# A change to a kernel

A Trainium2 kernel in Tile for eight cores. Each change is traced through the code before it is run; then its result is given, and at the end why.

## The inputs

From the reference program:

~~~python
kernel_name = 'mk_seq_preln_d1_jaxref_r8_dd3721'
_drawn_inputs = setup_float32
def setup_float32(seed: int=0):
    np.random.seed(seed)
    _w = jnp.asarray
    def _L0_attn_setup():
        import jax, jax.numpy as jnp
        import numpy as np
        B, L, D_IN, D_OUT, H, WIN = (1, 256, 128, 128, 16, 64)
        D_H = D_OUT // H
        key = jax.random.key(0)
        ks = jax.random.split(key, 5)
        s = 0.02
        return {'x': jax.random.normal(ks[0], (B, L, D_IN), dtype=jnp.float32), 'Wq': jax.random.normal(ks[1], (D_IN, D_OUT), dtype=jnp.float32) * s, 'Wk': jax.random.normal(ks[2], (D_IN, D_OUT), dtype=jnp.float32) * s, 'Wv': jax.random.normal(ks[3], (D_IN, D_OUT), dtype=jnp.float32) * s, 'Wo': jax.random.normal(ks[4], (D_OUT, D_IN), dtype=jnp.float32) * s}
    _L0_attn_in = _L0_attn_setup()
    def _L0_ffn_setup():
        import jax, jax.numpy as jnp
        import numpy as np
        TOP_K = 2
        CAPACITY_FACTOR = 1.0
        key = jax.random.key(0)
        ks = jax.random.split(key, 4)
        sl, bs, hs, ffn, E = (256, 8, 128, 512, 8)
        x = jax.random.normal(ks[0], (sl, bs, hs), dtype=jnp.float32)
        w_router = jax.random.normal(ks[1], (hs, E), dtype=jnp.float32) * 0.02
        w1 = jax.random.normal(ks[2], (E, hs, ffn), dtype=jnp.float32) * 0.02
        w2 = jax.random.normal(ks[3], (E, ffn, hs), dtype=jnp.float32) * 0.02
        bias = jnp.zeros((1, 1, hs), dtype=jnp.float32)
        return {'x': x, 'w_router': w_router, 'w1': w1, 'w2': w2, 'bias': bias}
    _L0_ffn_in = _L0_ffn_setup()
    _d = {'L0_attn_x': _L0_attn_in['x'], 'L0_attn_Wq': _L0_attn_in['Wq'], 'L0_attn_Wk': _L0_attn_in['Wk'], 'L0_attn_Wv': _L0_attn_in['Wv'], 'L0_attn_Wo': _L0_attn_in['Wo'], 'L0_ffn_w_router': _L0_ffn_in['w_router'], 'L0_ffn_w1': _L0_ffn_in['w1'], 'L0_ffn_w2': _L0_ffn_in['w2'], 'L0_ffn_bias': _L0_ffn_in['bias']}
    _x0 = _d['L0_attn_x']
    _d['L0_attn_x'] = jax.random.normal(jax.random.fold_in(jax.random.key(0), 1), (8, 1024, 128), dtype=_x0.dtype)
    del _x0
    return _d
def setup_float32(seed=0):
    import zlib
    import numpy as np
    out = dict(_drawn_inputs(seed))
    spreads = {'L0_ffn_bias': (0.0, 0.1)}
    factors = {'L0_attn_Wq': 8.0,
     'L0_attn_Wk': 8.0,
     'L0_attn_Wv': 8.0,
     'L0_attn_Wo': 7.971,
     'L0_ffn_w_router': 5.303,
     'L0_ffn_w1': 4.756,
     'L0_ffn_w2': 4.689}
    for name, (base, spread) in spreads.items():
        noise = np.random.default_rng([zlib.crc32(name.encode()), seed]).standard_normal(out[name].shape)
        drawn = base * np.exp(spread * noise) if base else spread * noise
        out[name] = jnp.asarray(drawn.astype(out[name].dtype))
    for name, factor in factors.items():
        out[name] = (out[name] * factor).astype(out[name].dtype)
    return out
def setup_inputs():
    return {k: jnp.asarray(v).astype(jnp.bfloat16) for k, v in setup_float32(0).items()}
~~~

## The kernel

This version passes the check below. Parts that the changes do not touch are left out, as marked.

~~~python
import ml_dtypes
import numpy as np
import concourse.bass as bass
from concourse import mybir
F32 = mybir.dt.float32
BF16 = mybir.dt.bfloat16
F16 = mybir.dt.float16
ALU = mybir.AluOpType
AF = mybir.ActivationFunctionType
AX = mybir.AxisListType
CORES = ("core_a", "core_b", "hbm")
SSCALE = 2.0**-16
def input_shard_spec():
    return {"L0_attn_x": (CORES, None, None)}
def _consts():
    p = np.arange(128)
    s = p // 32
    i = p % 32
    ident = np.eye(128)
    selT = (i[:, None] == i[None, :]).astype(np.float32)
    c = np.arange(96)
    age = c[None, :] - i[:, None]
    tri = np.where((age >= 0) & (age < 64), 0.0, -30000.0)
    tri4 = np.tile(tri, (1, 4))
# ... lines 25 to 28 left out
    iota = np.tile((1000 + np.arange(128))[None, :], (128, 1))
    lstrict = (p[:, None] < p[None, :]).astype(np.float32)
    cb = np.concatenate([lstrict, iota], 1).astype(np.float16)
    tb = np.tile(-1e-6 * np.arange(8), (128, 2))
# ... lines 33 to 39 left out
def kernel(tc, ins, outs):
# ... lines 41 to 44 left out
    Q = range(4)
    ET = mybir.EngineType
    with (
        tc.tile_pool(name="w", bufs=1) as wp,
        tc.tile_pool(name="act", bufs=1) as ap,
        tc.tile_pool(name="tmp", bufs=2) as tp,
        tc.tile_pool(name="psb", bufs=2, space=bass.MemoryType.PSUM) as pb,
        tc.tile_pool(name="psa", bufs=2, space=bass.MemoryType.PSUM) as pa,
        tc.tile_pool(name="pss", bufs=2, space=bass.MemoryType.PSUM) as pss,
    ):
        big = lambda: pb.tile([128, 2, 512], F32, name="big")
        accb = lambda: pa.tile([128, 512], F32, name="accb")
        sm = lambda: pss.tile([128, 512], F32, name="sm")
        sm16 = lambda: pss.tile([128, 1024], F16, name="sm16", tag="sm")
        xv = x[0].rearrange("(q p c) d -> p q c d", q=4, c=2)
        xsa = ap.tile([128, 4, 2, 128], BF16, name="xs")
        xs = [xsa[:, q] for q in Q]
        ca = wp.tile([128, 816], F16, name="ca")
        cf = wp.tile([128, 16], F32, name="cf")
        cb = wp.tile([128, 256], F16, name="cb")
        sones = wp.tile([128, 32], BF16, name="sones")
        wqkv = [wp.tile([128, 128], BF16, name=f"wqkv{k}") for k in range(4)]
        wr = wp.tile([128, 8], BF16, name="wr")
        bias = wp.tile([128, 128], BF16, name="bias")
        lt = wp.tile([128, 64], F32, name="lt")
        w1 = wp.tile([128, 8, 512], BF16, name="w1")
        w2 = wp.tile([128, 8, 4, 128], BF16, name="w2")
# ... lines 72 to 75 left out
        nc.sync.dma_start(out=wqkv[1][:], in_=ins["L0_attn_Wk"][:, :])
        nc.scalar.preload_act_table_set("natural_log_exp_and_others")
        nc.sync.dma_start(out=wqkv[2][:], in_=ins["L0_attn_Wv"][:, :])
        nc.sync.dma_start(out=ca[:, 128:816], in_=ca_d[:, 128:816])
# ... lines 80 to 99 left out
        ones = wp.tile([128, 128], F16, name="ones")
        mhalf = wp.tile([128, 2], F32, name="mhalf")
        nc.gpsimd.memset(mhalf[:], -0.5)
        eps = wp.tile([128, 1], F32, name="eps")
        nc.vector.memset(eps[:], 1e-5)
        nc.vector.memset(ones[:], 1.0)
        def bn(src):
            st = tp.tile([128, 2, 6], F32, name="st", bufs=4)
            mv = tp.tile([128, 2, 2], F32, name="mv", bufs=8)
            for c in range(2):
                nc.vector.bn_stats(out=st[:, c], in_=src[:, c])
            for c in range(2):
                nc.vector.bn_aggr(out=mv[:, c], in_=st[:, c])
            return mv
        def rstd_act(mv):
            r = tp.tile([128, 2], F32, name="rstd", bufs=8)
            nc.scalar.activation(r[:], mv[:, :, 1], AF.Ln, bias=eps[:])
            nc.scalar.activation(r[:], r[:], AF.Exp, scale=-0.5)
            return r
        def rstd_pool(mv):
            r = tp.tile([128, 2], F32, name="rstd", bufs=8)
            nc.gpsimd.tensor_scalar(out=r[:], in0=mv[:, :, 1], scalar1=1e-5, scalar2=None, op0=ALU.add)
            nc.gpsimd.tensor_tensor(out=r[:], in0=r[:], in1=mhalf[:], op=ALU.pow)
            return r
        def normalize(src, dst, mv, r):
            for c in range(2):
                nc.vector.tensor_scalar(
                    out=dst[:, c], in0=src[:, c], scalar1=mv[:, c, 0:1], scalar2=r[:, c : c + 1],
                    op0=ALU.subtract, op1=ALU.mult,
                )
        qT = [ap.tile([128, 320], F16, name=f"qT{q}") for q in Q]
        kx = [ap.tile([128, 8, 4, 32], F16, name=f"kx{q}") for q in Q]
        vx = [ap.tile([128, 8, 4, 4, 8], F16, name=f"vx{q}") for q in Q]
        kT = [ap.tile([128, 256], F16, name=f"kT{q}") for q in Q]
        vc = [ap.tile([128, 8, 4, 8], F16, name=f"vc{q}") for q in Q]
        xnT = [ap.tile([128, 256], F16, name=f"xnT{q}") for q in Q]
        nc.gpsimd.memset(qT[3][:, 256:320], 0.0)
        S = {}
        zr = wp.tile([128, 512], F16, name="zr")
        nc.vector.memset(zr[:], 0.0)
        def h_bn(q):
            S["mv", q] = bn(xs[q])
        def h_rs(q):
            S["r", q] = rstd_act(S["mv", q])
        def h_norm(q):
            xn = tp.tile([128, 2, 128], F16, name="xn", bufs=3)
            normalize(xs[q], xn, S["mv", q], S["r", q])
            S["xn", q] = xn
        def h_T(q):
            ps = sm16()
            for c in range(2):
                nc.tensor.transpose(ps[:, c * 128 : (c + 1) * 128], S["xn", q][:, c], ident)
            S["hps", q] = ps
        def h_xt(q):
            nc.vector.tensor_copy(
                out=xnT[q][:].rearrange("p (t c) -> p c t", c=2),
                in_=S["hps", q][:, 0:256].rearrange("p (c t) -> p c t", c=2),
            )
        def h_qk(q):
            ps = sm()
            S["qk", q] = ps
            nc.tensor.matmul(ps[:, 0:256], wqkv[0][:], xnT[q][:], start=True, stop=True)
            nc.tensor.matmul(ps[:, 256:512], wqkv[1][:], xnT[q][:], start=True, stop=True)
        def h_cp(q):
            ps = S["qk", q]
            nc.scalar.copy(kT[q][:], ps[:, 256:512])
            nc.scalar.copy(qT[q][:, 0:256], ps[:, 0:256])
            if q:
                nc.gpsimd.tensor_copy(out=qT[q - 1][:, 256:320], in_=qT[q][:, 0:64])
        def h_kx(q, lo=0, n=8):
            sh = [128, n, 4, 32]
            nc.vector.tensor_tensor(
                out=kx[q][:, lo : lo + n],
                in0=kT[q][:].rearrange("p (b i) -> p b i", i=32)[:, lo : lo + n].unsqueeze(2).broadcast_to(sh),
                in1=hm.unsqueeze(1).broadcast_to(sh), op=ALU.mult,
            )
        def h_v(q):
            ps = sm()
            for b in range(8):
                for s in range(4):
                    nc.tensor.matmul(
                        ps[32 * s : 32 * s + 32, 32 * b : 32 * b + 32], xnT[q][:, 32 * b : 32 * b + 32],
                        wqkv[2][:].rearrange("p (g s d) -> p g s d", g=4, s=4)[:, :, s], start=True, stop=True,
                    )
            S["v", q] = ps
        def h_vc(q, dve=False):
            ps = S["v", q]
            if dve:
                nc.vector.tensor_copy(out=vc[q][:].rearrange("p b g d -> p (b g d)"), in_=ps[:, 0:256])
            else:
                nc.scalar.copy(vc[q][:].rearrange("p b g d -> p (b g d)"), ps[:, 0:256])
        def h_vx(q):
            sh = [128, 32, 4, 8]
            nc.vector.tensor_tensor(
                out=vx[q][:].rearrange("p b g s d -> p (b g) s d"),
                in0=vc[q][:].rearrange("p b g d -> p (b g) d").unsqueeze(2).broadcast_to(sh),
                in1=vm.unsqueeze(1).broadcast_to(sh), op=ALU.mult,
            )
# ... lines 198 to 200 left out
        quads = [slice(32 * g, 32 * g + 32) for g in range(4)]
        def sc(G, gp):
            q, u = divmod(G, 2)
            ps = big()
            S["sc", G, gp] = ps
            for gg in range(2):
                r = quads[2 * gp + gg]
                nc.tensor.matmul(
                    ps[:, gg, 0:384].rearrange("p (j k c) -> p j k c", j=4, k=3)[:, :, 0:3:2],
                    selT[r], tri2[r], start=True, stop=False, skip_group_check=True,
                )
            for j in range(4):
                b = 4 * u + j
                for gg in range(2):
                    r = quads[2 * gp + gg]
                    nc.tensor.matmul(
                        ps[:, gg, j * 96 : (j + 1) * 96], kx[q][r, b].rearrange("p s i -> p (s i)"),
                        qT[q][r, b * 32 : b * 32 + 96], start=False, stop=True, skip_group_check=True,
                    )
        def ex_(G, gp):
            P = tp.tile([128, 2, 384], BF16, name="P", bufs=6)
            nc.scalar.activation(P[:], S["sc", G, gp][:, :, 0:384], AF.Exp, scale=8.0**-0.5)
            S["P", G, gp] = P
        def pv(G):
            q, u = divmod(G, 2)
            Ps = [S["P", G, 0], S["P", G, 1]]
            if u == 1 and q < 3:
                acc[q + 1] = accb()
            for j in range(4):
                b = 4 * u + j
                gb = 8 * q + b
                for qq in (q, q + 1):
                    lo, hi = max(32 * gb, 256 * qq), min(32 * gb + 96, 256 * qq + 256)
                    if lo >= hi or qq > 3:
                        continue
                    for k in range(2):
                        for g in range(4):
                            lhsT = vx[q][:, b, g].rearrange("p s d -> p (s d)") if k == 0 else sones[:]
                            oo = k * 256 - 256 * qq
                            nc.tensor.matmul(
                                acc[qq][quads[g], lo + oo : hi + oo], lhsT,
                                Ps[g // 2][:, g % 2, j * 96 + lo - 32 * gb : j * 96 + hi - 32 * gb],
                                start=(first[qq] < 4), stop=False, skip_group_check=True,
                            )
                            first[qq] += 1
        def warm(q, n):
            for k in range(n):
                nc.tensor.matmul(
                    acc[q][:], zr[:, 0:128], zr[:], start=(first[q] == 0), stop=False, skip_group_check=True
                )
        x2a = ap.tile([128, 4, 2, 128], F32, name="x2")
        xfa = ap.tile([128, 4, 2, 128], F16, name="xf")
        qva = ap.tile([128, 64, 2], F16, name="qv")
        x2, xf = [x2a[:, q] for q in Q], [xfa[:, q] for q in Q]
        sel = ap.tile([128, 4, 2, 8], F16, name="sel")
        lg = ap.tile([128, 4, 2, 8], F32, name="lg")
        m8 = ap.tile([128, 4, 2, 8], F32, name="m8")
        OHa = ap.tile([128, 4, 2, 8, 64], F16, name="OH")
        OH = [OHa[:, q] for q in Q]
        def p_ls(q):
            ls = tp.tile([128, 256], F32, name="ls", bufs=3)
            S["ls", q] = ls
            nc.scalar.activation(ls[:], acc[q][:, 256:512], AF.Ln)
            nc.scalar.activation(ls[:], ls[:], AF.Exp, scale=-1.0)
        def p_ctx(q):
            ls = S["ls", q]
            ctx = ap.tile([128, 256], F16, name=f"ctx{q}")
            nc.vector.scalar_tensor_tensor(
                out=ctx[:], in0=acc[q][:, 0:256], scalar=SSCALE, in1=ls[:], op0=ALU.mult, op1=ALU.mult
            )
            S["ctx", q] = ctx
        okr = ap.tile([128, 4, 256], F16, name="okr")
        bad = ap.tile([128, 1], mybir.dt.int32, name="bad")
        def p_pr(q):
            pr = tp.tile([128, 256], F16, name="pr", bufs=4)
            S["pr", q] = pr
            nc.vector.scalar_tensor_tensor(
                out=pr[:], in0=S["ls", q][:], scalar=2.0**60, in1=acc[q][:, 256:512], op0=ALU.min, op1=ALU.mult
            )
        def p_chk(q):
            pr = S["pr", q]
            cl = tp.tile([128, 256], F16, name="cl")
            nc.vector.tensor_scalar(out=cl[:], in0=pr[:], scalar1=0.95, scalar2=1.05, op0=ALU.max, op1=ALU.min)
            nc.vector.tensor_tensor(out=okr[:, q], in0=cl[:], in1=pr[:], op=ALU.is_equal)
        def r_ok():
            ps = sm()
            for q in Q:
                nc.tensor.matmul(ps[:, 0:256], ones[:], okr[:, q], start=(q == 0), stop=(q == 3))
            nc.vector.tensor_reduce(out=bad[:], in_=ps[:, 0:256], axis=AX.X, op=ALU.min)
        def r_bad(redo):
            rv = nc.values_load(bad[0:1, 0:1], min_val=0, max_val=512)
            with tc.If(rv < 512):
                t1 = lambda n, shape, dt=F16: tp.tile([128, *shape], dt, name="bd" + n, bufs=1)
                B = big()
                qa, ka, na = t1("qa", [1024]), t1("ka", [1088]), t1("na", [1088])
                qq, kq, nq = t1("qq", [128]), t1("kq", [192]), t1("nq", [192])
                km, fm, v, v4 = t1("km", [4, 192]), t1("fm", [192], F32), t1("v", [2, 128]), t1("v4", [2, 32])
                dn, sc_, mx, E = t1("dn", [4, 192], F32), t1("sc", [4, 192], F32), t1("mx", [4], F32), t1("E", [4, 192])
                su, PT, cx = t1("su", [4], F32), t1("PT", [2, 512]), t1("cx", [128])
                cA, cT, hg = t1("cA", [1024]), t1("cT", [256]), t1("hg", [4])
# ... lines 301 to 311 left out
                with tc.For_i(0, 8) as j:
# ... lines 313 to 315 left out
                    nc.vector.tensor_copy(out=nq[:], in_=na[:, bass.ds(j * 128, 192)])
                    nc.tensor.matmul(B[:, 0, 0:128], nq[:, 0:128], wqkv[2][:], start=True, stop=True)
                    nc.tensor.matmul(B[0:64, 1, 0:128], nq[:, 128:192], wqkv[2][:], start=True, stop=True)
                    nc.vector.tensor_copy(out=v[:, 0], in_=B[:, 0, 0:128])
                    nc.vector.tensor_copy(out=v[0:64, 1], in_=B[0:64, 1, 0:128])
                    with tc.For_i(0, 4) as g:
# ... lines 322 to 328 left out
                        for a in range(2):
                            nc.tensor.matmul(
                                B[:, a, 0:384].rearrange("p (s j) -> p s j", s=2), qq[:], km[:, 2 * a : 2 * a + 2],
                                start=True, stop=True,
                            )
                        for a in range(2):
# ... lines 335 to 361 left out
                        for s in range(4):
                            hs, ss = slice(8 * s, 8 * s + 8), slice(128 * s, 128 * s + 128)
                            nc.tensor.matmul(B[:, 0, hs], PT[:, 0, ss], v4[:, 0, hs], start=True, stop=False)
                            nc.tensor.matmul(B[:, 0, hs], PT[0:64, 1, ss], v4[0:64, 1, hs], start=False, stop=True)
                        nc.vector.tensor_copy(out=cx[:, bass.ds(g * 32, 32)], in_=B[:, 0, 0:32])
                    nc.tensor.transpose(tr[:, 0:128], cx[:], ident)
                    nc.vector.tensor_copy(out=cA[:, bass.ds(j * 128, 128)], in_=tr[:, 0:128])
                with tc.For_i(0, 4) as q:
                    nc.vector.tensor_copy(out=cT[:], in_=cA[:, bass.ds(q * 256, 256)])
                    nc.vector.tensor_copy(out=xsq[:], in_=xsa[:, bass.ds(q, 1)].rearrange("p a c d -> p (a c) d"))
                    for c in range(2):
                        nc.tensor.matmul(
                            B[:, 0, c * 128 : c * 128 + 128], cT[:].rearrange("p (t c) -> p c t", c=2)[:, c], wqkv[3][:],
                            start=True, stop=True,
                        )
                    nc.vector.tensor_tensor(
# ... lines 378 to 394 left out
                    for c in range(2):
                        nc.tensor.matmul(
                            B[:, 0, c * 8 : c * 8 + 8], xfT[:, c * 128 : (c + 1) * 128], wr[:], start=True, stop=True
                        )
                    nc.vector.tensor_tensor(out=lgq[:], in0=B[:, 0, 0:16], in1=cf[:], op=ALU.add)
# ... lines 400 to 406 left out
                    for dst, src in ((lg, lgq), (m8, mq), (sel, sq)):
                        nc.vector.tensor_copy(
                            out=dst[:, bass.ds(q, 1)].rearrange("p a c e -> p (a c e)"), in_=src[:]
                        )
                    nc.tensor.matmul(B[:, 0, 0:16], lstrict, sq[:], start=True, stop=True)
                    w2_ = lambda t: t.unsqueeze(2).broadcast_to([128, 16, 2])
                    nc.vector.scalar_tensor_tensor(
# ... lines 414 to 422 left out
                with tc.For_i(0, 1):
                    for f, *a in redo:
                        f(*a, B)
        def p_wo(q):
            ps = sm()
            S["pps", q] = ps
            for c in range(2):
                nc.tensor.matmul(
                    ps[:, c * 128 : c * 128 + 128], S["ctx", q][:].rearrange("p (t c) -> p c t", c=2)[:, c], wqkv[3][:],
                    start=True, stop=True,
                )
        def p_res(q):
            ps = S["pps", q]
            nc.vector.tensor_tensor(
                out=x2[q], in0=ps[:, 0:256].rearrange("p (c d) -> p c d", c=2), in1=xs[q], op=ALU.add
            )
            S["mv2", q] = bn(x2[q])
            S["r2", q] = rstd_pool(S["mv2", q])
        def p_norm(q):
            normalize(x2[q], xf[q], S["mv2", q], S["r2", q])
            nc.gpsimd.tensor_tensor(
                out=x2[q], in0=x2[q], in1=bias[:].unsqueeze(1).broadcast_to([128, 2, 128]), op=ALU.add
            )
        def p_T(q):
            xt_ps = S["pps", q][:, 256:384].bitcast(F16)
            for c in range(2):
                nc.tensor.transpose(xt_ps[:, c * 128 : (c + 1) * 128], xf[q][:, c], ident)
        def p_xf(q):
            ps = S["pps", q]
            xfT = tp.tile([128, 256], F16, name="xfT")
            S["xfT", q] = xfT
            nc.vector.tensor_copy(out=xfT[:], in_=ps[:, 256:384].bitcast(F16))
        def p_lg(q):
            ps = S["pps", q]
            xfT = S["xfT", q]
            for c in range(2):
                nc.tensor.matmul(
                    ps[:, 384 + c * 8 : 392 + c * 8], xfT[:, c * 128 : (c + 1) * 128], wr[:], start=True, stop=True
                )
        def p_rt(q):
            ps = S["pps", q]
            nc.vector.tensor_tensor(
                out=lg[:, q], in0=ps[:, 384:400].rearrange("p (c e) -> p c e", c=2),
                in1=cf[:].rearrange("p (c e) -> p c e", c=2), op=ALU.add,
            )
            for c in range(2):
                nc.vector.max(out=m8[:, q, c], in_=lg[:, q, c])
            nc.vector.tensor_tensor(
                out=sel[:, q], in0=lg[:, q], in1=m8[:, q, :, 1:2].broadcast_to([128, 2, 8]), op=ALU.is_ge
            )
        def p_rk(q):
            ps = S["pps", q]
            nc.tensor.matmul(
                ps[:, 448:464], lstrict, sel[:, q].rearrange("p c e -> p (c e)"), start=True, stop=True
            )
        def p_qv(q):
            ps = S["pps", q]
            qv = qva[:, 16 * q : 16 * q + 16]
            nc.vector.scalar_tensor_tensor(
                out=qv, in0=sel[:, q].rearrange("p c e -> p (c e)").unsqueeze(2).broadcast_to([128, 16, 2]), scalar=1000.0, in1=ps[:, 448:464].unsqueeze(2).broadcast_to([128, 16, 2]),
                op0=ALU.mult, op1=ALU.add,
            )
        def p_oh(q, eng=None):
            qv = qva[:, 16 * q : 16 * q + 16]
            (eng or nc.vector).tensor_tensor(
                out=OH[q].rearrange("p c e (j k) -> p (c e) j k", k=2), in0=qv.unsqueeze(2).broadcast_to([128, 16, 32, 2]),
                in1=iota[0].rearrange("p (j k) -> p j k", k=2).unsqueeze(1).broadcast_to([128, 16, 32, 2]), op=ALU.is_equal,
            )
        W16 = ap.tile([128, 64, 2], F16, name="W16")
        ct = ap.tile([128, 8], F32, name="ct")
        ovf = ap.tile([128, 5], mybir.dt.int32, name="ovf")
        cts = ap.tile([128, 8, 8], F32, name="cts")
        rks = ap.tile([128, 64], F32, name="rks")
        ex = ap.tile([128, 8, 8], F32, name="rex")
        def r_cnt():
            cps = sm()
            S["cps"] = cps
            nc.tensor.matmul(cps[:, 0:64], ones[:], sel[:].rearrange("p q c e -> p (q c e)"), start=True, stop=True)
        def r_send(cc, recv):
            cps = S["cps"]
            nc.vector.tensor_reduce(
                out=ct[:], in_=cps[:, 0:64].rearrange("p (a e) -> p e a", e=8), axis=AX.X, op=ALU.add
            )
            S["inc"] = cc.remote_dma_broadcast_einops(cts[:], ct[:], remote_sem=recv, repeat="R p f -> S p R f")
        def r_flag():
            nc.vector.tensor_reduce(
                out=ovf[:, 0:4], in_=S["cps"][:, 0:64].rearrange("p (q a) -> p q a", q=4), axis=AX.X, op=ALU.max
            )
            nc.vector.tensor_reduce(out=ovf[:, 4:5], in_=S["cps"][:, 0:64], axis=AX.X, op=ALU.max)
        def r_over():
            rv = nc.values_load(ovf[0:1, 4:5], min_val=0, max_val=128)
            with tc.If(rv > 64):
                op = lambda n, *shape: tp.tile([128, *shape], F16, name="ov" + n, bufs=1)
                B = big()
                oh, ow, xg, wt = op("h", 2, 8, 64), op("w", 2, 8, 64), op("x", 8, 2, 64), op("t", 8, 128)
                h = tp.tile([128, 8, 4, 128], BF16, name="ovg", bufs=1)
                ys = op("y", 8, 128)
                pairs = lambda t: t[:].rearrange("p c e (j k) -> p (c e) j k", k=2)
                wide = lambda t: t.unsqueeze(2).broadcast_to([128, 16, 32, 2])
                tps = B[:, 0].bitcast(F16)
                xq = op("f", 2, 128)
                with tc.For_i(0, 4) as q:
                    rq = nc.values_load(ovf[0:1, bass.ds(q, 1)], min_val=0, max_val=128)
                    with tc.If(rq > 64):
                        nc.vector.tensor_copy(out=xq[:], in_=xfa[:, bass.ds(q, 1)].rearrange("p a c d -> p (a c) d"))
                        nc.vector.tensor_tensor(
                            out=pairs(oh), in0=wide(qva[:, bass.ds(q * 16, 16)]),
                            in1=iota[1].rearrange("p (j k) -> p j k", k=2).unsqueeze(1).broadcast_to([128, 16, 32, 2]),
                            op=ALU.is_equal,
                        )
                        nc.vector.tensor_tensor(
                            out=pairs(ow), in0=pairs(oh), in1=wide(W16[:, bass.ds(q * 16, 16)]), op=ALU.mult
                        )
                        for e in range(8):
                            for c in range(2):
                                nc.tensor.transpose(tps[64 * c : 64 * c + 64, 128 * e : 128 * e + 128], ow[:, c, e], ident)
                        nc.vector.tensor_copy(out=wt[:].rearrange("p e t -> p (e t)"), in_=tps)
                        for c in range(2):
                            nc.tensor.matmul(
                                B[:, c], xq[:, c], oh[:, c].rearrange("p e j -> p (e j)"), start=True, stop=True
                            )
                        nc.scalar.copy(
                            xg[:].rearrange("p e c j -> p c e j"), B[:].rearrange("p c (e j) -> p c e j", e=8)
                        )
                        for e in range(8):
                            for f in range(4):
                                nc.tensor.matmul(
                                    B[:, e % 2, f * 128 : f * 128 + 128], w1[:, e].rearrange("p (f c) -> p c f", c=4)[:, f],
                                    xg[:, e].rearrange("p c j -> p (c j)"), start=True, stop=True,
                                )
                            nc.scalar.activation(
                                h[:, e].rearrange("p f s -> p (f s)"), B[:, e % 2], AF.Gelu_apprx_tanh
                            )
                        for e in range(8):
                            for f in range(4):
                                nc.tensor.matmul(
                                    B[:, e // 4, e % 4 * 128 : e % 4 * 128 + 128], h[:, e, f], w2[:, e, f],
                                    start=(f == 0), stop=(f == 3),
                                )
                        nc.vector.tensor_copy(out=ys[:].rearrange("p (a e) d -> p a (e d)", a=2), in_=B[:])
                        for e in range(8):
                            for c in range(2):
                                nc.tensor.matmul(
                                    B[:, c, 0:128], wt[64 * c : 64 * c + 64, e], ys[64 * c : 64 * c + 64, e],
                                    start=(e == 0), stop=(e == 7),
                                )
                        xr = x2a[:, bass.ds(q, 1)].rearrange("p a c d -> p (a c) d")
                        nc.vector.tensor_tensor(out=xr, in0=B[:, :, 0:128], in1=xr, op=ALU.add)
        def r_rank():
            sh = [128, 4, 2, 8]
            rps = sm()
            rv = rps[:, 0:64].rearrange("p (q c e) -> p q c e", q=4, c=2)
            for c in range(2):
                nc.tensor.matmul(
                    rv, lstrict, sel[:, :, c : c + 1].broadcast_to(sh), start=(c == 0), stop=False, skip_group_check=True
                )
            nc.tensor.matmul(rv[:, :, 1], ident, sel[:, :, 0], start=False, stop=False, skip_group_check=True)
            for q in range(3):
                for c in range(2):
                    nc.tensor.matmul(
                        rps[:, 16 * (q + 1) : 64], ones[:],
                        sel[:, q, c : c + 1].broadcast_to([128, 2 * (3 - q), 8]),
                        start=False, stop=False, skip_group_check=True,
                    )
            nc.vector.tensor_copy(out=rks[:], in_=rps[:, 0:64])
        def r_soft():
            l3 = lg[:].rearrange("p q c e -> p (q c) e")
            m3 = m8[:].rearrange("p q c e -> p (q c) e")
            d = tp.tile([128, 8, 8], F32, name="rd")
            nc.vector.tensor_tensor(out=d[:], in0=l3, in1=m3[:, :, 0:1].broadcast_to([128, 8, 8]), op=ALU.subtract)
            t = tp.tile([128, 8, 8], F32, name="rt")
            tanh = nc.scalar.activation(t[:], d[:], AF.Tanh, scale=0.5)
            nc.vector.tensor_scalar(out=d[:], in0=t[:], scalar1=-1.0, scalar2=1.0, op0=ALU.mult, op1=ALU.add)
            nc.vector.reciprocal(out=d[:], in_=d[:])
            nc.vector.scalar_tensor_tensor(out=ex[:], in0=t[:], scalar=1.0, in1=d[:], op0=ALU.add, op1=ALU.mult)
            se = tp.tile([128, 8], F32, name="se")
            nc.vector.tensor_reduce(out=se[:], in_=ex[:], axis=AX.X, op=ALU.add)
            nc.vector.reciprocal(out=se[:], in_=se[:])
            s3 = sel[:].rearrange("p q c e -> p (q c) e")
            nc.vector.tensor_tensor(out=ex[:], in0=ex[:], in1=se[:].unsqueeze(2).broadcast_to([128, 8, 8]), op=ALU.mult)
            nc.vector.tensor_tensor(out=ex[:], in0=ex[:], in1=s3, op=ALU.mult)
        def r_valid(cc, recv):
            cc.wait_inc(recv, S["inc"], acquire=[cts[:]])
            cm = tp.tile([128, 8, 8], F32, name="cm")
            nc.vector.tensor_tensor(out=cm[:], in0=cts[:], in1=lt[:].rearrange("p (a b) -> p a b", a=8), op=ALU.mult)
            base = tp.tile([128, 8], F32, name="base")
            nc.vector.tensor_reduce(out=base[:], in_=cm[:].rearrange("p r e -> p e r"), axis=AX.X, op=ALU.add)
            rk = tp.tile([128, 8, 8], F32, name="rk")
            nc.vector.tensor_tensor(
                out=rk[:], in0=rks[:].rearrange("p (a e) -> p a e", e=8),
                in1=base[:].unsqueeze(1).broadcast_to([128, 8, 8]), op=ALU.add,
            )
            nc.vector.scalar_tensor_tensor(
                out=W16[:], in0=rk[:].rearrange("p a e -> p (a e)").unsqueeze(2).broadcast_to([128, 64, 2]), scalar=2047.5,
                in1=ex[:].rearrange("p a e -> p (a e)").unsqueeze(2).broadcast_to([128, 64, 2]), op0=ALU.is_lt, op1=ALU.mult,
            )
        mine = [ap.tile([128, 256], BF16, name=f"mine{q}") for q in Q]
        every = [ap.tile([128, 8, 256], BF16, name=f"every{q}") for q in Q]
        def f_gather(q, ps=None):
            if ps is None:
                S["xg", q] = tp.tile([128, 8, 2, 64], F16, name="xg")
                ps = big()
            S["gps", q] = ps
            for c in range(2):
                nc.tensor.matmul(
                    ps[:, c], xf[q][:, c], OH[q][:, c].rearrange("p e j -> p (e j)"), start=True, stop=True
                )
        def f_xg(q, ps=None):
            ps, xg = S["gps", q], S["xg", q]
            nc.scalar.copy(xg[:].rearrange("p e c j -> p c e j"), ps[:].rearrange("p c (e j) -> p c e j", e=8))
        def f_up(q, e2, ps=None):
            if ps is None:
                ps = big()
                S["h", q, e2] = tp.tile([128, 2, 4, 128], BF16, name="hT", bufs=12)
            for ee in range(2):
                e = 2 * e2 + ee
                for f in range(4):
                    nc.tensor.matmul(
                        ps[:, ee, f * 128 : f * 128 + 128], w1[:, e].rearrange("p (f c) -> p c f", c=4)[:, f],
                        S["xg", q][:, e].rearrange("p c j -> p (c j)"), start=True, stop=True,
                    )
            h = S["h", q, e2]
            nc.scalar.activation(h[:].rearrange("p a f s -> p a (f s)"), ps[:], AF.Gelu_apprx_tanh)
        def f_ow(q):
            ow = tp.tile([128, 2, 8, 64], F16, name="ow")
            S["ow", q] = ow
            nc.vector.tensor_tensor(
                out=ow[:].rearrange("p c e (j k) -> p (c e) j k", k=2),
                in0=OH[q].rearrange("p c e (j k) -> p (c e) j k", k=2),
                in1=W16[:, 16 * q : 16 * q + 16].unsqueeze(2).broadcast_to([128, 16, 32, 2]), op=ALU.mult,
            )
        def f_oht(q):
            tps = sm16()
            S["tps", q] = tps
            for e in range(8):
                for c in range(2):
                    nc.tensor.transpose(
                        tps[64 * c : 64 * c + 64, 128 * e : 128 * e + 128], S["ow", q][:, c, e], ident
                    )
        def f_ohc(q):
            OHT = tp.tile([128, 8, 128], F16, name="OHT")
            nc.vector.tensor_copy(out=OHT[:].rearrange("p e t -> p (e t)"), in_=S["tps", q][:])
            S["OHT", q] = OHT
        def f_down(q, e2, ps=None):
            if e2 % 2 == 0 and ps is None:
                S["y", q, e2 // 2] = accb()
            yv = S["y", q, e2 // 2][:].rearrange("p (e d) -> p e d", e=4)
            for ee in range(2):
                e = 2 * e2 + ee
                for f in range(4):
                    nc.tensor.matmul(
                        yv[:, e % 4], S["h", q, e2][:, ee, f], w2[:, e, f], start=(f == 0), stop=(f == 3)
                    )
        def f_ys(q, e4):
            if e4 == 0:
                S["ys", q] = tp.tile([128, 8, 128], F16, name="ys", bufs=3)
            nc.vector.tensor_copy(
                out=S["ys", q][:, 4 * e4 : 4 * e4 + 4], in_=S["y", q, e4][:].rearrange("p (e d) -> p e d", e=4)
            )
        def f_comb(q):
            ops = big()
            S["ops", q] = ops
            for e in range(8):
                for c in range(2):
                    nc.tensor.matmul(
                        ops[:, c, 0:128], S["OHT", q][64 * c : 64 * c + 64, e], S["ys", q][64 * c : 64 * c + 64, e],
                        start=(e == 0), stop=(e == 7),
                    )
        def f_out(q):
            ops = S["ops", q]
            nc.vector.tensor_tensor(
                out=mine[q][:].rearrange("p (c d) -> p c d", c=2), in0=ops[:, :, 0:128], in1=x2[q], op=ALU.add
            )
        def ship(q, cc, sem):
            inc = cc.remote_dma_broadcast_einops(every[q][:], mine[q][:], remote_sem=sem, repeat="R p f -> S p R f")
            cc.wait_inc(sem, inc, acquire=[every[q][:]])
            nc.sync.dma_start(
                out=out[:, 256 * q : 256 * q + 256, :].rearrange("r (p c) d -> p r (c d)", c=2), in_=every[q][:]
            )
        with tc.collective(
            replica_groups=[list(range(8))], shared_outs=[cts[:]] + [e[:] for e in every], sems=5
        ) as cc, tc.manual_schedule(engines={ET.PE, ET.Activation, ET.DVE}):
            warm(0, 8)
            h_bn(0)
            h_bn(1)
            h_rs(0)
            h_rs(1)
            h_norm(0)
            h_T(0)
            warm(0, 1)
            h_xt(0)
            h_qk(0)
            h_norm(1)
            h_T(1)
            h_v(0)
            h_cp(0)
            h_vc(0)
            h_xt(1)
            h_qk(1)
            warm(0, 2)
            h_kx(0, 0, 4)
            h_cp(1)
            sc(0, 0)
            sc(0, 1)
            ex_(0, 0)
            h_kx(0, 4, 4)
            h_bn(2)
            h_bn(3)
            h_v(1)
            warm(0, 2)
            ex_(0, 1)
            h_vx(0)
            h_kx(1)
            h_rs(2)
            h_rs(3)
            h_vc(1)
            sc(1, 0)
            sc(1, 1)
            ex_(1, 0)
            ex_(1, 1)
            h_norm(2)
            h_T(2)
            h_norm(3)
            warm(0, 1)
            pv(0)
            h_xt(2)
            h_vx(1)
            h_T(3)
            sc(2, 0)
            h_qk(2)
            h_cp(2)
            sc(2, 1)
            ex_(2, 0)
            ex_(2, 1)
            h_xt(3)
            h_kx(2)
            warm(0, 1)
            pv(1)
            h_qk(3)
            h_v(2)
            sc(3, 0)
            warm(1, 1)
            sc(3, 1)
            h_cp(3)
            h_vc(2, True)
            ex_(3, 0)
            ex_(3, 1)
            h_vx(2)
            h_kx(3)
            warm(1, 1)
            pv(2)
            h_v(3)
            h_vc(3, True)
            sc(4, 0)
            p_ls(0)
            p_ctx(0)
            p_pr(0)
            ex_(4, 0)
            sc(4, 1)
            ex_(4, 1)
            h_vx(3)
            warm(1, 2)
            pv(3)
            p_wo(0)
            p_res(0)
            sc(5, 0)
            warm(2, 1)
            p_ls(1)
            p_ctx(1)
            p_pr(1)
            ex_(5, 0)
            sc(5, 1)
            ex_(5, 1)
            warm(2, 1)
            pv(4)
            p_wo(1)
            p_norm(0)
            p_chk(0)
            p_T(0)
            p_xf(0)
            p_res(1)
            sc(6, 0)
            p_lg(0)
            p_rt(0)
            warm(2, 1)
            sc(6, 1)
            ex_(6, 0)
            ex_(6, 1)
            pv(5)
            p_rk(0)
            p_norm(1)
            p_chk(1)
            p_qv(0)
            sc(7, 0)
            p_T(1)
            p_ls(2)
            p_oh(0)
            p_ctx(2)
            p_pr(2)
            ex_(7, 0)
            warm(3, 1)
            sc(7, 1)
            ex_(7, 1)
            p_wo(2)
            pv(6)
            p_xf(1)
            p_res(2)
            p_lg(1)
            p_rt(1)
            warm(3, 1)
            f_gather(0)
            f_xg(0)
            pv(7)
            p_rk(1)
            p_ls(3)
            nc.scalar.preload_act_table_set("gelu_apprx_tanh_and_others")
            p_norm(2)
            p_chk(2)
            p_ctx(3)
            p_pr(3)
            p_qv(1)
            f_up(0, 0)
            p_T(2)
            p_wo(3)
            p_oh(1)
            p_xf(2)
            p_res(3)
            p_lg(2)
            f_gather(1)
            p_rt(2)
            p_rk(2)
            f_xg(1)
            f_up(0, 1)
            p_norm(3)
            p_chk(3)
            p_T(3)
            p_qv(2)
            f_down(0, 0)
            p_xf(3)
            r_ok()
            p_lg(3)
            f_up(0, 2)
            p_rt(3)
            f_down(0, 1)
            r_bad([(f_gather, 0), (f_xg, 0), (f_up, 0, 0), (f_gather, 1), (f_xg, 1), (f_up, 0, 1), (f_down, 0, 0), (f_up, 0, 2), (f_down, 0, 1)])
            r_cnt()
            p_rk(3)
            r_send(cc, cc.sems[0])
            r_flag()
            p_qv(3)
            f_ys(0, 0)
            f_up(0, 3)
            f_down(0, 2)
            p_oh(2)
            f_up(1, 0)
            f_down(0, 3)
            r_rank()
            f_ys(0, 1)
            r_soft()
            f_up(1, 1)
            f_down(1, 0)
            f_gather(2)
            f_xg(2)
            f_up(1, 2)
            f_down(1, 1)
            f_ys(1, 0)
            p_oh(3)
            f_up(1, 3)
            f_down(1, 2)
            f_up(2, 0)
            f_down(1, 3)
            r_valid(cc, cc.sems[0])
            r_over()
            f_ow(0)
            f_ys(1, 1)
            f_up(2, 1)
            f_oht(0)
            f_ohc(0)
            f_down(2, 0)
            f_gather(3)
            f_xg(3)
            f_up(2, 2)
            f_ow(1)
            f_comb(0)
            f_out(0)
            ship(0, cc, cc.sems[1])
            f_down(2, 1)
            f_ys(2, 0)
            f_oht(1)
            f_up(2, 3)
            f_ohc(1)
            f_down(2, 2)
            f_ow(2)
            f_up(3, 0)
            f_comb(1)
            f_out(1)
            ship(1, cc, cc.sems[2])
            f_down(2, 3)
            f_ys(2, 1)
            f_ow(3)
            f_up(3, 1)
            f_oht(2)
            f_ohc(2)
            f_down(3, 0)
            f_up(3, 2)
            f_comb(2)
            f_out(2)
            ship(2, cc, cc.sems[3])
            f_down(3, 1)
            f_ys(3, 0)
            f_oht(3)
            f_ohc(3)
            f_up(3, 3)
            f_down(3, 2)
            f_down(3, 3)
            f_ys(3, 1)
            f_comb(3)
            f_out(3)
            ship(3, cc, cc.sems[4])
~~~

## The check

Each version is built for the chip and then run in the instruction-level simulator with its race detector on. The run must end, and the outputs must be finite and agree with the reference within bounds. A version can fail by a data race, a semaphore race, a deadlock, NaN or inf, wrong values, a read of memory that it has not written, or a refusal by the build. The simulator fills memory that was never written with NaN and refuses most reads of bytes that still belong to an earlier tile. Tile gives a tile its slot at its first write; tiles of one tag take their slots in the order in which the code first writes them, while other ready work may be reordered; a deadlock over slots is found when the kernel is built.

## Change 1, to the kernel above

~~~diff
--- before.py
+++ after.py
@@ -702,7 +702,14 @@
         with tc.collective(
             replica_groups=[list(range(8))], shared_outs=[cts[:]] + [e[:] for e in every], sems=5
         ) as cc, tc.manual_schedule(engines={ET.PE, ET.Activation, ET.DVE}):
-            warm(0, 8)
+            warm(0, 1)
+            warm(0, 1)
+            warm(0, 1)
+            warm(0, 1)
+            warm(0, 1)
+            warm(0, 1)
+            warm(0, 1)
+            warm(0, 1)
             h_bn(0)
             h_bn(1)
             h_rs(0)
@@ -719,7 +726,8 @@
             h_vc(0)
             h_xt(1)
             h_qk(1)
-            warm(0, 2)
+            warm(0, 1)
+            warm(0, 1)
             h_kx(0, 0, 4)
             h_cp(1)
             sc(0, 0)
@@ -729,213 +737,209 @@
             h_bn(2)
             h_bn(3)
             h_v(1)
-            warm(0, 2)
+            warm(0, 1)
+            warm(0, 1)
             ex_(0, 1)
             h_vx(0)
             h_kx(1)
             h_rs(2)
             h_rs(3)
             h_vc(1)
+            h_norm(2)
             sc(1, 0)
+            warm(0, 1)
             sc(1, 1)
             ex_(1, 0)
-            ex_(1, 1)
-            h_norm(2)
+            pv(0)
             h_T(2)
             h_norm(3)
-            warm(0, 1)
-            pv(0)
+            h_T(3)
+            ex_(1, 1)
+            sc(2, 0)
             h_xt(2)
-            h_vx(1)
-            h_T(3)
-            sc(2, 0)
+            ex_(2, 0)
             h_qk(2)
+            pv(1)
             h_cp(2)
             sc(2, 1)
-            ex_(2, 0)
+            h_vx(1)
+            p_ls(0)
+            h_kx(2)
+            h_xt(3)
             ex_(2, 1)
-            h_xt(3)
-            h_kx(2)
-            warm(0, 1)
-            pv(1)
+            h_v(2)
+            p_ctx(0)
+            sc(4, 0)
+            h_vc(2, True)
+            warm(1, 1)
+            p_pr(0)
+            p_wo(0)
+            ex_(4, 0)
+            sc(3, 1)
             h_qk(3)
-            h_v(2)
+            p_res(0)
+            ex_(3, 1)
             sc(3, 0)
-            warm(1, 1)
-            sc(3, 1)
+            ex_(3, 0)
+            p_chk(0)
+            pv(2)
+            h_vx(2)
+            sc(4, 1)
+            pv(3)
             h_cp(3)
-            h_vc(2, True)
-            ex_(3, 0)
-            ex_(3, 1)
-            h_vx(2)
+            p_norm(0)
+            h_v(3)
+            ex_(4, 1)
+            p_ls(1)
+            sc(5, 0)
             h_kx(3)
-            warm(1, 1)
-            pv(2)
-            h_v(3)
             h_vc(3, True)
-            sc(4, 0)
-            p_ls(0)
-            p_ctx(0)
-            p_pr(0)
-            ex_(4, 0)
-            sc(4, 1)
-            ex_(4, 1)
-            h_vx(3)
-            warm(1, 2)
-            pv(3)
-            p_wo(0)
-            p_res(0)
-            sc(5, 0)
-            warm(2, 1)
-            p_ls(1)
+            sc(5, 1)
+            p_T(0)
             p_ctx(1)
+            pv(4)
+            p_xf(0)
+            p_lg(0)
             p_pr(1)
             ex_(5, 0)
-            sc(5, 1)
+            h_vx(3)
+            p_wo(1)
             ex_(5, 1)
+            p_rt(0)
+            sc(6, 0)
+            sc(6, 1)
             warm(2, 1)
-            pv(4)
-            p_wo(1)
-            p_norm(0)
-            p_chk(0)
-            p_T(0)
-            p_xf(0)
+            p_rk(0)
             p_res(1)
-            sc(6, 0)
-            p_lg(0)
-            p_rt(0)
-            warm(2, 1)
-            sc(6, 1)
+            p_qv(0)
+            p_oh(0)
+            pv(5)
+            sc(7, 1)
             ex_(6, 0)
+            sc(7, 0)
             ex_(6, 1)
-            pv(5)
-            p_rk(0)
+            p_ls(2)
+            p_ctx(2)
+            ex_(7, 1)
+            pv(6)
             p_norm(1)
+            p_wo(2)
+            f_gather(0)
+            ex_(7, 0)
+            p_T(1)
+            pv(7)
+            warm(3, 1)
+            p_res(2)
+            p_xf(1)
+            p_lg(1)
+            warm(3, 1)
+            f_xg(0)
             p_chk(1)
-            p_qv(0)
-            sc(7, 0)
-            p_T(1)
-            p_ls(2)
-            p_oh(0)
-            p_ctx(2)
-            p_pr(2)
-            ex_(7, 0)
-            warm(3, 1)
-            sc(7, 1)
-            ex_(7, 1)
-            p_wo(2)
-            pv(6)
-            p_xf(1)
-            p_res(2)
-            p_lg(1)
+            p_ls(3)
             p_rt(1)
-            warm(3, 1)
-            f_gather(0)
-            f_xg(0)
-            pv(7)
+            nc.scalar.preload_act_table_set("gelu_apprx_tanh_and_others")
             p_rk(1)
-            p_ls(3)
-            nc.scalar.preload_act_table_set("gelu_apprx_tanh_and_others")
             p_norm(2)
-            p_chk(2)
-            p_ctx(3)
-            p_pr(3)
-            p_qv(1)
             f_up(0, 0)
             p_T(2)
+            f_up(0, 1)
+            p_qv(1)
+            p_ctx(3)
             p_wo(3)
+            p_xf(2)
             p_oh(1)
-            p_xf(2)
-            p_res(3)
+            p_pr(3)
             p_lg(2)
             f_gather(1)
+            p_chk(3)
+            f_xg(1)
+            f_down(0, 0)
+            p_res(3)
+            p_pr(2)
+            f_up(0, 2)
             p_rt(2)
+            p_chk(2)
+            f_down(0, 1)
+            f_up(1, 0)
             p_rk(2)
-            f_xg(1)
-            f_up(0, 1)
+            p_qv(2)
+            f_up(1, 1)
             p_norm(3)
-            p_chk(3)
+            r_ok()
             p_T(3)
-            p_qv(2)
-            f_down(0, 0)
+            f_down(1, 0)
             p_xf(3)
-            r_ok()
+            f_up(1, 2)
             p_lg(3)
-            f_up(0, 2)
+            p_oh(2)
             p_rt(3)
-            f_down(0, 1)
-            r_bad([(f_gather, 0), (f_xg, 0), (f_up, 0, 0), (f_gather, 1), (f_xg, 1), (f_up, 0, 1), (f_down, 0, 0), (f_up, 0, 2), (f_down, 0, 1)])
+            f_up(1, 3)
+            f_down(1, 1)
+            r_bad([(f_gather, 0), (f_xg, 0), (f_gather, 1), (f_xg, 1), (f_up, 0, 0), (f_up, 0, 1), (f_up, 0, 2), (f_up, 1, 0), (f_up, 1, 1), (f_up, 1, 2), (f_up, 1, 3), (f_down, 0, 0), (f_down, 0, 1), (f_down, 1, 0), (f_down, 1, 1)])
+            p_rk(3)
+            f_ys(0, 0)
+            p_qv(3)
             r_cnt()
-            p_rk(3)
+            f_up(0, 3)
+            f_gather(2)
             r_send(cc, cc.sems[0])
-            r_flag()
-            p_qv(3)
-            f_ys(0, 0)
-            f_up(0, 3)
+            f_ys(1, 0)
             f_down(0, 2)
-            p_oh(2)
-            f_up(1, 0)
-            f_down(0, 3)
-            r_rank()
-            f_ys(0, 1)
+            p_oh(3)
+            f_xg(2)
             r_soft()
-            f_up(1, 1)
-            f_down(1, 0)
-            f_gather(2)
-            f_xg(2)
-            f_up(1, 2)
-            f_down(1, 1)
-            f_ys(1, 0)
-            p_oh(3)
-            f_up(1, 3)
             f_down(1, 2)
-            f_up(2, 0)
-            f_down(1, 3)
-            r_valid(cc, cc.sems[0])
-            r_over()
-            f_ow(0)
-            f_ys(1, 1)
-            f_up(2, 1)
-            f_oht(0)
-            f_ohc(0)
-            f_down(2, 0)
             f_gather(3)
             f_xg(3)
+            f_down(1, 3)
+            f_up(2, 0)
+            r_rank()
+            f_ys(1, 1)
+            r_flag()
+            r_valid(cc, cc.sems[0])
+            f_up(2, 1)
+            f_down(0, 3)
             f_up(2, 2)
+            f_down(2, 0)
+            f_ow(0)
             f_ow(1)
+            f_down(2, 1)
+            f_up(3, 0)
+            f_up(3, 1)
+            f_ys(2, 0)
+            f_oht(0)
+            f_ys(0, 1)
+            f_oht(1)
+            f_ow(3)
+            f_up(2, 3)
+            f_down(2, 2)
+            f_up(3, 2)
+            f_down(3, 0)
+            f_ohc(0)
+            f_up(3, 3)
+            f_down(2, 3)
+            f_ohc(1)
+            f_ow(2)
+            f_down(3, 1)
+            r_over()
             f_comb(0)
-            f_out(0)
-            ship(0, cc, cc.sems[1])
-            f_down(2, 1)
-            f_ys(2, 0)
-            f_oht(1)
-            f_up(2, 3)
-            f_ohc(1)
-            f_down(2, 2)
-            f_ow(2)
-            f_up(3, 0)
             f_comb(1)
-            f_out(1)
-            ship(1, cc, cc.sems[2])
-            f_down(2, 3)
             f_ys(2, 1)
-            f_ow(3)
-            f_up(3, 1)
-            f_oht(2)
-            f_ohc(2)
-            f_down(3, 0)
-            f_up(3, 2)
-            f_comb(2)
-            f_out(2)
-            ship(2, cc, cc.sems[3])
-            f_down(3, 1)
             f_ys(3, 0)
             f_oht(3)
+            f_out(1)
+            f_oht(2)
             f_ohc(3)
-            f_up(3, 3)
+            f_out(0)
             f_down(3, 2)
+            f_ohc(2)
             f_down(3, 3)
+            f_comb(2)
             f_ys(3, 1)
+            ship(0, cc, cc.sems[1])
+            ship(1, cc, cc.sems[2])
             f_comb(3)
+            f_out(2)
             f_out(3)
+            ship(2, cc, cc.sems[3])
             ship(3, cc, cc.sems[4])
~~~

### Trace

1. The hunks in order.
 - Hunk 1: `warm(0, 8)` becomes eight `warm(0, 1)`; same instructions on acc[0] (tag accb).
 - Hunk 2: `warm(0, 2)` becomes two singles.
 - Hunk 3, front part: reorders the h_, sc, ex_, pv and p_ calls. Touches tags big (2 slots), sm/sm16 (2), accb (2), P (6), ls (3), pr (4), xn (3). `sc(4, 0)` goes before sc(3,x), `sc(7, 1)` before `ex_(6, 0)`, `p_pr(2)` after `f_down(0, 0)`. Some warms go.
 - Hunk 3, middle: f_up/f_down of q=1 move before `r_bad`, whose redo list grows to 15 entries; `p_oh(2)` moves before it.
 - Hunk 3, tail: `r_flag` after `r_rank`, `r_over` after the f_ow calls, f_oht/f_ohc/f_comb/f_out/ship reordered; tags ow (2), OHT (2), ys (3), hT (12), xg (2).
 No shape, operand or dtype changes, and no new name appears.

2. Warms. `start=(first[q] == 0)`, and warm does not raise `first`. All warm(0) calls come before `pv(0)`, so each writes zeros with start; pv's first four matmuls, one per quadrant, start again. `warm(1, 1)` follows `pv(1)`, which makes acc[1]; `warm(2, 1)` follows `pv(3)`; both `warm(3, 1)` follow `pv(7)`. Those have start=False and add zero. The Trainium skill's PSUM page says a matmul without first_mm adds where the bit is set and overwrites where clear, so an unwritten column gets 0 and a written one keeps its sum. `p_ls(3)` stands after the second one. Harmless.

3. Does any sc read keys or queries too early? sc(2,x) (q=1,u=0) reads qT[1] up to 3*32+96=192: h_cp(1), h_kx(1) precede. `sc(4, 0)` (q=2,u=0) reads qT[2] to column 192 and kx[2]: h_cp(2), h_kx(2) precede, h_cp(3) not needed. sc(3,x) (q=1,u=1) reads to 7*32+96=320, columns 256:320 written by h_cp(2), earlier. sc(5,x) needs h_cp(3): earlier than `sc(5, 0)`. sc(6,x), sc(7,x) need h_kx(3) and the memset: earlier. All sources are written first.

4. pv inputs. pv(0): ex_(0,0), ex_(0,1), h_vx(0). pv(1): ex_(1,1) stands before it, and acc[1] is made there. pv(2): h_vx(1) earlier, both P(2,x). pv(3): ex_(3,1), ex_(3,0) both earlier. pv(4): h_vx(2), P(4,x). pv(5) precedes sc(7,1). pv(6): h_vx(3). pv(7): ex_(7,0) earlier. p_ls(0) follows pv(1), p_ls(1) follows pv(3), p_ls(2) follows pv(5), p_ls(3) follows pv(7): each acc is complete when read.

5. Tag big: can `sc(7, 1)` hang? sc(6,0) and sc(6,1) hold both slots, and their readers `ex_(6, 0)` and `ex_(6, 1)` are coded later. PE blocks at sc(7,1). ACT's queue goes ex_(5,1), ex_(6,0), ex_(6,1). ex_(6,0) needs sc(6,0), already issued, and a P slot; P(5,x) is freed by pv(5), before sc(7,1) on PE. So ACT proceeds, releases slot one for sc(7,1), and ex_(6,1) releases the other for sc(7,0). No edge runs from ex_(6,x) to sc(7,x). `h_v(0)`, untouched, has the same form: third sm tile while h_cp(0) and h_xt(1) are coded later. No cycle.

6. Other big tiles. sc(4,0), sc(3,1), sc(3,0) alternate with their ex_ calls, at most one older live tile. `f_gather(0)` comes with sc(7,0) live and sc(7,1) read by ex_(7,1), earlier. r_bad and r_over take `B` with every earlier tile's reader coded before. comb(0), comb(1) fill both slots; f_out(1), f_out(0) precede f_comb(2). Enough.

7. P (6): at ex_(3,0) live are (2,0),(2,1),(4,0),(3,1),(3,0), five; pv(2), pv(3) then free four. Fits.

8. Tag sm, in order: h_T(2), h_T(3), h_qk(2), h_v(2), p_wo(0), h_qk(3), h_v(3), p_wo(1), p_wo(2), p_wo(3), r_ok, r_cnt, r_rank, f_oht(0), (1), (3), (2). h_qk(2) gets h_T(2)'s slot after h_xt(2). p_wo(0) stays live to p_qv(0); h_qk(3) and h_v(3) share the other slot, h_cp(3) between them. p_wo(2) follows p_qv(0), p_wo(3) follows p_qv(1), r_ok follows p_qv(2). cps lives from r_cnt to r_flag beside r_rank's tile, and r_flag precedes f_oht(0). f_ohc(0), f_ohc(1) precede f_oht(3). No third tile is needed.

9. Tag accb: `f_down(0, 0)` comes before `p_pr(2)`, so acc[2] is live. acc[3] had p_ls(3), p_ctx(3), p_pr(3) before, so a slot is free. Even if acc[2]'s slot were wanted, DVE reaches p_pr(2) through p_chk(3) and p_res(3), whose p_wo(3) is earlier on PE. y(1,0) follows p_pr(2). y(0,1) follows f_ys(0,0); y(1,1) follows f_ys(1,0); y(2,0) follows f_ys(1,1); y(2,1) and y(3,0) follow f_ys(0,1) and f_ys(2,0); y(3,1) follows f_ys(2,1). At most two throughout.

10. Per-token chains. For q=0..3 the order p_ctx, p_wo, p_res, p_norm, p_T, p_xf, p_lg, p_rt, p_rk, p_qv, p_oh, f_gather holds, q=3 with r_bad before p_rk(3). p_chk runs 0,1,3,2, all before r_ok, so okr is whole.

11. Redo list: is what ran before r_bad repeated? Run: f_gather/f_xg 0 and 1; f_up(0,0..2), f_up(1,0..3); f_down(0,0),(0,1),(1,0),(1,1). Fifteen, all listed, gathers before ups before downs. xg(0) and xg(1) are live, since f_xg(2) comes later; y(0,0) and y(1,0) are unread until f_ys after r_bad. `p_oh(2)` is now ahead; the OH rewrite in r_bad's tail is left out, so whether OH[2] is refreshed on that branch cannot be read. The branch is only for sums outside the 0.95–1.05 test.

12. Remaining tags. hT: the 13th tile, f_up(3,1), follows many f_downs. xg(2) follows f_up(0,3); xg(3) follows f_up(1,3). ow(3) follows f_oht(0), ow(2) follows f_oht(1). OHT(3), OHT(2) follow f_comb(0), f_comb(1). ys(3) follows f_comb(0), and f_ys(0,1), f_ys(1,1) precede those combs.

13. Does the late `r_over` miss its consumers? It reads ovf (r_flag), W16 (r_valid), qva and xfa, and adds into x2a; every f_out follows it. f_ow reads only OH and W16, which it leaves alone. r_valid has rks and ex from r_rank and r_soft, and r_send before it. The five semaphores keep one use each.

14. ACT tables: the gelu preload stands after p_ls(3), the last Ln/Exp on the usual path, and before f_up(0,0).

15. Weighing. No read precedes its write, and slot waits resolve along ACT and DVE queues. The riskiest access is sc(7,1)'s write into sc(6,0)'s slot, closed by `ex_(6, 0)` needing only earlier PE work. The residual doubt is the unseen OH part of r_bad. The forecast is a pass.

Verdict before the run: it passes the check (chance of passing: 90 in 100).

### Result

The version passed the check.

## Why change 1 passed

A near version deadlocked:

~~~text
concourse.bass_interp.DeadlockException: Deadlock detected!
Tile big_1955 (needed by I-1954, BassTileConditionalBlock from kernel.py::514) is waiting for a slot of tag 'big' (without tag= or offset=, a tile's tag is its name) of pool 'psb' (bufs=2); all of that tag's slots are held by big_1849, big_1866.
If the tiles on a line above must be live at the same time, raise bufs= for their tag or give some of them another tag.
Core 0, ins I-2103, InstTensorTensor from kernel.py::693 deadlocked waiting for instruction I-2102, InstTensorTensor from kernel.py::570 to complete in instruction I-2103
[cut]
~~~

From that version to this one (the hunks that bear on the fault; one other is left out):

~~~diff
--- before.py
+++ after.py
@@ -754,187 +756,187 @@
             h_T(3)
             ex_(1, 1)
+            sc(2, 0)
             h_xt(2)
-            h_xt(3)
             ex_(2, 0)
-            sc(1, 0)
             h_qk(2)
-            h_vx(1)
-            ex_(1, 0)
-            h_v(3)
+            pv(1)
             h_cp(2)
             sc(2, 1)
+            h_vx(1)
+            p_ls(0)
+            h_kx(2)
+            h_xt(3)
             ex_(2, 1)
-            pv(1)
-            p_ls(0)
-            h_vc(3, True)
             h_v(2)
-            h_kx(2)
-            h_vx(3)
+            p_ctx(0)
+            sc(4, 0)
+            h_vc(2, True)
+            warm(1, 1)
+            p_pr(0)
+            p_wo(0)
+            ex_(4, 0)
             sc(3, 1)
+            h_qk(3)
+            p_res(0)
+            ex_(3, 1)
             sc(3, 0)
-            h_vc(2, True)
-            ex_(3, 1)
+            ex_(3, 0)
+            p_chk(0)
             pv(2)
-            p_ctx(0)
-            h_qk(3)
-            ex_(3, 0)
-            p_wo(0)
+            h_vx(2)
             sc(4, 1)
-            sc(4, 0)
-            warm(1, 1)
-            h_vx(2)
+            pv(3)
             h_cp(3)
-            p_pr(0)
-            pv(3)
-            p_res(0)
+            p_norm(0)
+            h_v(3)
             ex_(4, 1)
-            ex_(4, 0)
-            sc(5, 1)
             p_ls(1)
             sc(5, 0)
+            h_kx(3)
+            h_vc(3, True)
+            sc(5, 1)
+            p_T(0)
+            p_ctx(1)
             pv(4)
-            p_chk(0)
-            h_kx(3)
-            p_norm(0)
-            p_ctx(1)
-            p_T(0)
+            p_xf(0)
+            p_lg(0)
+            p_pr(1)
+            ex_(5, 0)
+            h_vx(3)
             p_wo(1)
-            p_pr(1)
-            p_xf(0)
+            ex_(5, 1)
+            p_rt(0)
             sc(6, 0)
-            ex_(5, 1)
-            ex_(5, 0)
-            p_lg(0)
+            sc(6, 1)
+            warm(2, 1)
+            p_rk(0)
             p_res(1)
-            p_rt(0)
-            sc(6, 1)
+            p_qv(0)
+            p_oh(0)
             pv(5)
+            sc(7, 1)
             ex_(6, 0)
-            warm(3, 1)
-            p_rk(0)
-            p_qv(0)
+            sc(7, 0)
             ex_(6, 1)
-            sc(7, 0)
             p_ls(2)
-            sc(7, 1)
+            p_ctx(2)
+            ex_(7, 1)
+            pv(6)
             p_norm(1)
-            pv(6)
-            p_oh(0)
-            p_ctx(2)
+            p_wo(2)
+            f_gather(0)
             ex_(7, 0)
             p_T(1)
+            pv(7)
+            warm(3, 1)
+            p_res(2)
             p_xf(1)
-            f_gather(0)
             p_lg(1)
+            warm(3, 1)
+            f_xg(0)
+            p_chk(1)
+            p_ls(3)
+            p_rt(1)
+            nc.scalar.preload_act_table_set("gelu_apprx_tanh_and_others")
+            p_rk(1)
+            p_norm(2)
+            f_up(0, 0)
+            p_T(2)
+            f_up(0, 1)
+            p_qv(1)
+            p_ctx(3)
+            p_wo(3)
+            p_xf(2)
+            p_oh(1)
+            p_pr(3)
+            p_lg(2)
+            f_gather(1)
+            p_chk(3)
+            f_xg(1)
+            f_down(0, 0)
+            p_res(3)
             p_pr(2)
-            ex_(7, 1)
-            p_rt(1)
-            p_chk(1)
-            p_wo(2)
-            pv(7)
-            f_xg(0)
-            p_rk(1)
-            p_qv(1)
-            warm(3, 1)
-            p_ls(3)
-            p_oh(1)
-            p_ctx(3)
-            nc.scalar.preload_act_table_set("gelu_apprx_tanh_and_others")
-            f_up(0, 0)
-            f_gather(1)
-            p_res(2)
-            p_pr(3)
-            p_wo(3)
-            p_res(3)
-            p_norm(2)
-            f_xg(1)
-            f_up(0, 1)
-            f_down(0, 0)
+            f_up(0, 2)
+            p_rt(2)
+            p_chk(2)
+            f_down(0, 1)
             f_up(1, 0)
-            p_T(2)
-            p_chk(2)
-            p_xf(2)
+            p_rk(2)
+            p_qv(2)
             f_up(1, 1)
-            p_lg(2)
-            f_down(0, 1)
             p_norm(3)
-            p_rt(2)
+            r_ok()
             p_T(3)
-            p_chk(3)
-            f_up(0, 2)
-            p_rk(2)
             f_down(1, 0)
             p_xf(3)
+            f_up(1, 2)
             p_lg(3)
-            p_qv(2)
+            p_oh(2)
             p_rt(3)
-            p_oh(2)
+            f_up(1, 3)
+            f_down(1, 1)
+            r_bad([(f_gather, 0), (f_xg, 0), (f_gather, 1), (f_xg, 1), (f_up, 0, 0), (f_up, 0, 1), (f_up, 0, 2), (f_up, 1, 0), (f_up, 1, 1), (f_up, 1, 2), (f_up, 1, 3), (f_down, 0, 0), (f_down, 0, 1), (f_down, 1, 0), (f_down, 1, 1)])
+            p_rk(3)
+            f_ys(0, 0)
+            p_qv(3)
+            r_cnt()
             f_up(0, 3)
-            r_ok()
-            p_rk(3)
-            p_qv(3)
-            f_up(1, 2)
+            f_gather(2)
+            r_send(cc, cc.sems[0])
+            f_ys(1, 0)
+            f_down(0, 2)
             p_oh(3)
-            f_down(1, 1)
-            f_up(1, 3)
-            r_bad([(f_gather, 0), (f_xg, 0), (f_gather, 1), (f_xg, 1), (f_up, 0, 0), (f_up, 0, 1), (f_up, 0, 2), (f_up, 0, 3), (f_up, 1, 0), (f_up, 1, 1), (f_up, 1, 2), (f_up, 1, 3), (f_down, 0, 0), (f_down, 0, 1), (f_down, 1, 0), (f_down, 1, 1)])
-            f_ys(0, 0)
+            f_xg(2)
+            r_soft()
+            f_down(1, 2)
             f_gather(3)
-            f_ys(1, 0)
-            r_cnt()
+            f_xg(3)
+            f_down(1, 3)
+            f_up(2, 0)
             r_rank()
-            r_send(cc, cc.sems[0])
-            f_down(0, 2)
-            f_xg(3)
-            r_soft()
-            f_gather(2)
+            f_ys(1, 1)
             r_flag()
-            f_down(1, 2)
-            f_xg(2)
+            r_valid(cc, cc.sems[0])
+            f_up(2, 1)
+            f_down(0, 3)
+            f_up(2, 2)
+            f_down(2, 0)
+            f_ow(0)
+            f_ow(1)
+            f_down(2, 1)
             f_up(3, 0)
-            f_down(1, 3)
-            f_ys(1, 1)
-            f_up(2, 0)
-            f_down(0, 3)
             f_up(3, 1)
+            f_ys(2, 0)
+            f_oht(0)
             f_ys(0, 1)
+            f_oht(1)
+            f_ow(3)
+            f_up(2, 3)
+            f_down(2, 2)
+            f_up(3, 2)
             f_down(3, 0)
-            f_up(2, 1)
-            r_valid(cc, cc.sems[0])
-            f_down(2, 0)
-            f_ow(1)
-            f_up(2, 2)
-            f_ow(0)
+            f_ohc(0)
+            f_up(3, 3)
+            f_down(2, 3)
+            f_ohc(1)
+            f_ow(2)
             f_down(3, 1)
-            f_up(3, 2)
-            f_ys(3, 0)
-            f_oht(1)
-            f_oht(0)
-            f_ohc(1)
-            f_up(3, 3)
-            f_ohc(0)
-            f_ow(2)
-            f_up(2, 3)
-            f_down(2, 1)
-            f_oht(2)
+            r_over()
             f_comb(0)
             f_comb(1)
-            f_ow(3)
-            f_down(2, 2)
-            f_ys(2, 0)
-            f_down(2, 3)
+            f_ys(2, 1)
+            f_ys(3, 0)
+            f_oht(3)
+            f_out(1)
+            f_oht(2)
+            f_ohc(3)
+            f_out(0)
             f_down(3, 2)
+            f_ohc(2)
             f_down(3, 3)
-            f_ohc(2)
-            f_oht(3)
-            r_over()
-            f_out(1)
-            f_ys(2, 1)
-            f_out(0)
+            f_comb(2)
+            f_ys(3, 1)
             ship(0, cc, cc.sems[1])
-            f_ys(3, 1)
-            f_ohc(3)
             ship(1, cc, cc.sems[2])
-            f_comb(2)
             f_comb(3)
             f_out(2)
~~~

The most fragile place is `r_over()`, whose conditional block allocates `B = big()` from a tag with two slots. In the passing order `r_over()` stands before `f_comb(0)`. Every earlier `big` tile has had its reader coded by then: `f_up` holds its own `activation`, and `f_xg(3)` follows `f_gather(3)`. Both slots can therefore come free. `f_out(1)` and `f_out(0)` then follow `r_over()` and come before `f_comb(2)`.

The near version coded `f_comb(0)`, `f_comb(1)`, then `r_over()`, then `f_out(1)` and `f_out(0)`. The message says the block from kernel.py::514 waits for a `big` slot while big_1849 and big_1866 hold both. These are the two `f_comb` tiles: in the near order they are the last two `big` tiles coded before `r_over()`, and their names lie 17 apart, one tile and sixteen matmuls. Their only readers are the `f_out` calls.

Those calls could not run first. Counted back from line 702 in the first hunk of Change 1, line 514 is the `tc.If` of `r_over`, line 570 its closing `xr` add and line 693 the `tensor_tensor` of `f_out`. I-2103 (::693) waits for I-2102 (::570): `f_out` is coded after the block and reads the `x2` that this add may write. So the block waits for a slot, the slot waits for `f_out`, and `f_out` waits for the block.

The deciding rule comes from the message: a block's tile needs a free slot, and here both holders' readers depended on the block. The build found the cycle, so no program existed. The near order's other differences were not run separately.

On a chip. No chip run of this version is shown, and a pass in the simulator leaves that open.

The trace in hindsight. The forecast was right, and step 6 closes the real risk: "r_bad and r_over take `B` with every earlier tile's reader coded before". Step 13 adds "every `f_out` follows it", the dependence that completed the near version's cycle. Step 15 nevertheless ranks `sc(7, 1)` as riskiest; the near run points to `r_over` instead.

One false detail: step 1 says "f_up/f_down of q=1 move before `r_bad`". All four `f_up(1, x)` do, but of the downs only `f_down(1, 0)` and `f_down(1, 1)`; `f_down(1, 2)` and `f_down(1, 3)` stay after it. Step 11 lists them correctly, and its count of fifteen holds.

Step 11's OH doubt rests on left-out lines of `r_bad`. The pass does not show that the branch was taken, so that doubt stays open. The slot counts of steps 5 to 9 and 12 recount correctly, and the pass settles them.

To carry over. When a reordering moves a conditional block that allocates from a pool tag, check that each tile holding that tag's slots there has its reader coded before the block, above all when the reader also depends on what the block writes.
